# Zero-filling of the DRAM expert slots: which row ranges are cleared, and at what point of the schedule

A Trainium2 kernel in Tile, reviewed for correctness before it was run.

## The reference

~~~python
import numpy as np
import jax
import jax.numpy as jnp
def _softmax(x, axis=-1):
    return jax.nn.softmax(x, axis=axis)
def _gelu(x):
    return jax.nn.gelu(x, approximate=True)
def _silu(x):
    return jax.nn.silu(x)
def _sigmoid(x):
    return jax.nn.sigmoid(x)
def _layernorm(x, axis=-1, eps=1e-05):
    m = jnp.mean(x, axis=axis, keepdims=True)
    v = jnp.var(x, axis=axis, keepdims=True)
    return (x - m) / jnp.sqrt(v + eps)
def _scatter_add(tgt, idx, src, axis=0):
    return tgt.at[idx].add(src)
def _segment_sum(src, seg, n):
    return jax.ops.segment_sum(src, seg, n)
kernel_name = 'mk_macaron_d2_jaxref_r8_fcd4b0'
def setup_inputs(seed: int=0):
    np.random.seed(seed)
    _w = jnp.asarray
    def _L0_attn_setup():
        import jax, jax.numpy as jnp
        import numpy as np
        import math
        D_MODEL = 128
        N_HEADS = 16
        HEAD_DIM = D_MODEL // N_HEADS
        LAMBDA_INIT = 0.8 - 0.6 * math.exp(-0.3 * 0)
        EPS = 1e-06
        def _rope_cache(seq_len, head_dim, dtype):
            half = head_dim // 2
            inv_freq = 1.0 / 10000.0 ** (jnp.arange(half, dtype=jnp.float32) / max(half, 1))
            ang = jnp.arange(seq_len, dtype=jnp.float32)[:, None] * inv_freq[None, :]
            return (jnp.cos(ang).astype(dtype)[None, None], jnp.sin(ang).astype(dtype)[None, None])
        def _apply_rope(x, cos, sin):
            half = x.shape[-1] // 2
            x1, x2 = (x[..., :half], x[..., half:])
            return jnp.concatenate([x1 * cos - x2 * sin, x1 * sin + x2 * cos], axis=-1)
        key = jax.random.key(seed)
        ks = jax.random.split(key, 16)
        B, S, D = (2, 256, D_MODEL)
        s = 0.02
        return {'x': jax.random.normal(ks[0], (B, S, D), jnp.float32), 'Wq': jax.random.normal(ks[1], (2 * D, D), jnp.float32) * s, 'bq': jnp.zeros((2 * D,), jnp.float32), 'Wk': jax.random.normal(ks[2], (2 * D, D), jnp.float32) * s, 'bk': jnp.zeros((2 * D,), jnp.float32), 'Wv': jax.random.normal(ks[3], (D, D), jnp.float32) * s, 'bv': jnp.zeros((D,), jnp.float32), 'Wo': jax.random.normal(ks[4], (D, D), jnp.float32) * s, 'bo': jnp.zeros((D,), jnp.float32), 'head_norm_w': jnp.ones((N_HEADS, HEAD_DIM), jnp.float32), 'lq1': jax.random.normal(ks[5], (N_HEADS, HEAD_DIM), jnp.float32) * 0.1, 'lk1': jax.random.normal(ks[6], (N_HEADS, HEAD_DIM), jnp.float32) * 0.1, 'lq2': jax.random.normal(ks[7], (N_HEADS, HEAD_DIM), jnp.float32) * 0.1, 'lk2': jax.random.normal(ks[8], (N_HEADS, HEAD_DIM), jnp.float32) * 0.1}
    _L0_attn_in = _L0_attn_setup()
    def _L0_ffn_setup():
        import jax, jax.numpy as jnp
        import numpy as np
        D, H, E, K, S = (128, 256, 8, 2, 1)
        B, L = (4, 256)
        key = jax.random.key(seed)
        ks = jax.random.split(key, 9)
        std = 0.02
        return {'x': jax.random.normal(ks[0], (B, L, D), dtype=jnp.float32), 'router_w': jax.random.normal(ks[1], (E, D), dtype=jnp.float32) * std, 'experts_bias': jnp.zeros((E,), dtype=jnp.float32), 'w1': jax.random.normal(ks[2], (E, D, H), dtype=jnp.float32) * std, 'w3': jax.random.normal(ks[3], (E, D, H), dtype=jnp.float32) * std, 'w2': jax.random.normal(ks[4], (E, H, D), dtype=jnp.float32) * std, 'sw1': jax.random.normal(ks[5], (S, D, H), dtype=jnp.float32) * std, 'sw3': jax.random.normal(ks[6], (S, D, H), dtype=jnp.float32) * std, 'sw2': jax.random.normal(ks[7], (S, H, D), dtype=jnp.float32) * std}
    _L0_ffn_in = _L0_ffn_setup()
    def _L1_attn_setup():
        import jax, jax.numpy as jnp
        import numpy as np
        B, T, D, H = (4, 256, 128, 16)
        E = D // H
        DH = D // 4
        key = jax.random.key(seed)
        ks = jax.random.split(key, 9)
        s = D ** (-0.5)
        return {'x': jax.random.normal(ks[0], (B, T, D), jnp.float32), 'q_w': jax.random.normal(ks[1], (D, D), jnp.float32) * s, 'k_w': jax.random.normal(ks[2], (D, D), jnp.float32) * s, 'v_w': jax.random.normal(ks[3], (D, D), jnp.float32) * s, 'o_w': jax.random.normal(ks[4], (D, D), jnp.float32) * s, 'cs_w1': jax.random.normal(ks[5], (DH, D), jnp.float32) * s, 'cs_b1': jnp.zeros((DH,), jnp.float32), 'cs_w2': jax.random.normal(ks[6], (H, DH), jnp.float32) * DH ** (-0.5), 'cs_b2': jnp.zeros((H,), jnp.float32), 'decay_params': jax.random.normal(ks[7], (H, E), jnp.float32) + 3.0}
    _L1_attn_in = _L1_attn_setup()
    def _L1_ffn_setup():
        import jax, jax.numpy as jnp
        import numpy as np
        B, S, H, F, G = (8, 256, 128, 512, 128)
        EPS = 1e-05
        def _dequant(q, scales, g):
            K, N = q.shape
            w = (q.astype(jnp.float32) - 128.0).reshape(K // g, g, N) * scales[:, None, :]
            return w.reshape(K, N)
        key = jax.random.key(seed)
        ks = jax.random.split(key, 8)
        x = jax.random.normal(ks[0], (B, S, H), dtype=jnp.float32)
        ln_gamma = jnp.ones((H,), jnp.float32)
        ln_beta = jnp.zeros((H,), jnp.float32)
        fc1_q = jax.random.randint(ks[1], (H, F), 0, 32, dtype=jnp.int32)
        fc2_q = jax.random.randint(ks[2], (F, H), 0, 32, dtype=jnp.int32)
        fc1_scales = jax.random.uniform(ks[3], (H // G, F), jnp.float32) * 0.02 + 0.001
        fc2_scales = jax.random.uniform(ks[4], (F // G, H), jnp.float32) * 0.02 + 0.001
        fc1_bias = jax.random.normal(ks[5], (F,), jnp.float32) * 0.02
        fc2_bias = jax.random.normal(ks[6], (H,), jnp.float32) * 0.02
        return {'x': x, 'ln_gamma': ln_gamma, 'ln_beta': ln_beta, 'fc1_q': fc1_q, 'fc1_scales': fc1_scales, 'fc1_bias': fc1_bias, 'fc2_q': fc2_q, 'fc2_scales': fc2_scales, 'fc2_bias': fc2_bias}
    _L1_ffn_in = _L1_ffn_setup()
    _d = {'L0_attn_x': _L0_attn_in['x'], 'L0_attn_Wq': _L0_attn_in['Wq'], 'L0_attn_bq': _L0_attn_in['bq'], 'L0_attn_Wk': _L0_attn_in['Wk'], 'L0_attn_bk': _L0_attn_in['bk'], 'L0_attn_Wv': _L0_attn_in['Wv'], 'L0_attn_bv': _L0_attn_in['bv'], 'L0_attn_Wo': _L0_attn_in['Wo'], 'L0_attn_bo': _L0_attn_in['bo'], 'L0_attn_head_norm_w': _L0_attn_in['head_norm_w'], 'L0_attn_lq1': _L0_attn_in['lq1'], 'L0_attn_lk1': _L0_attn_in['lk1'], 'L0_attn_lq2': _L0_attn_in['lq2'], 'L0_attn_lk2': _L0_attn_in['lk2'], 'L0_ffn_router_w': _L0_ffn_in['router_w'], 'L0_ffn_experts_bias': _L0_ffn_in['experts_bias'], 'L0_ffn_w1': _L0_ffn_in['w1'], 'L0_ffn_w3': _L0_ffn_in['w3'], 'L0_ffn_w2': _L0_ffn_in['w2'], 'L0_ffn_sw1': _L0_ffn_in['sw1'], 'L0_ffn_sw3': _L0_ffn_in['sw3'], 'L0_ffn_sw2': _L0_ffn_in['sw2'], 'L1_attn_q_w': _L1_attn_in['q_w'], 'L1_attn_k_w': _L1_attn_in['k_w'], 'L1_attn_v_w': _L1_attn_in['v_w'], 'L1_attn_o_w': _L1_attn_in['o_w'], 'L1_attn_cs_w1': _L1_attn_in['cs_w1'], 'L1_attn_cs_b1': _L1_attn_in['cs_b1'], 'L1_attn_cs_w2': _L1_attn_in['cs_w2'], 'L1_attn_cs_b2': _L1_attn_in['cs_b2'], 'L1_attn_decay_params': _L1_attn_in['decay_params'], 'L1_ffn_ln_gamma': _L1_ffn_in['ln_gamma'], 'L1_ffn_ln_beta': _L1_ffn_in['ln_beta'], 'L1_ffn_fc1_q': _L1_ffn_in['fc1_q'], 'L1_ffn_fc1_scales': _L1_ffn_in['fc1_scales'], 'L1_ffn_fc1_bias': _L1_ffn_in['fc1_bias'], 'L1_ffn_fc2_q': _L1_ffn_in['fc2_q'], 'L1_ffn_fc2_scales': _L1_ffn_in['fc2_scales'], 'L1_ffn_fc2_bias': _L1_ffn_in['fc2_bias']}
    _x0 = _d['L0_attn_x']
    _d['L0_attn_x'] = jax.random.normal(jax.random.fold_in(jax.random.key(seed), 1), (16, 256, 128), dtype=_x0.dtype)
    del _x0
    return _d
def reference(L0_attn_x, L0_attn_Wq, L0_attn_bq, L0_attn_Wk, L0_attn_bk, L0_attn_Wv, L0_attn_bv, L0_attn_Wo, L0_attn_bo, L0_attn_head_norm_w, L0_attn_lq1, L0_attn_lk1, L0_attn_lq2, L0_attn_lk2, L0_ffn_router_w, L0_ffn_experts_bias, L0_ffn_w1, L0_ffn_w3, L0_ffn_w2, L0_ffn_sw1, L0_ffn_sw3, L0_ffn_sw2, L1_attn_q_w, L1_attn_k_w, L1_attn_v_w, L1_attn_o_w, L1_attn_cs_w1, L1_attn_cs_b1, L1_attn_cs_w2, L1_attn_cs_b2, L1_attn_decay_params, L1_ffn_ln_gamma, L1_ffn_ln_beta, L1_ffn_fc1_q, L1_ffn_fc1_scales, L1_ffn_fc1_bias, L1_ffn_fc2_q, L1_ffn_fc2_scales, L1_ffn_fc2_bias):
    def _L0_attn_ref(x, Wq, bq, Wk, bk, Wv, bv, Wo, bo, head_norm_w, lq1, lk1, lq2, lk2):
        import jax, jax.numpy as jnp
        import numpy as np
        import math
        D_MODEL = 128
        N_HEADS = 16
        HEAD_DIM = D_MODEL // N_HEADS
        LAMBDA_INIT = 0.8 - 0.6 * math.exp(-0.3 * 0)
        EPS = 1e-06
        def _rope_cache(seq_len, head_dim, dtype):
            half = head_dim // 2
            inv_freq = 1.0 / 10000.0 ** (jnp.arange(half, dtype=jnp.float32) / max(half, 1))
            ang = jnp.arange(seq_len, dtype=jnp.float32)[:, None] * inv_freq[None, :]
            return (jnp.cos(ang).astype(dtype)[None, None], jnp.sin(ang).astype(dtype)[None, None])
        def _apply_rope(x, cos, sin):
            half = x.shape[-1] // 2
            x1, x2 = (x[..., :half], x[..., half:])
            return jnp.concatenate([x1 * cos - x2 * sin, x1 * sin + x2 * cos], axis=-1)
        B, S, D = x.shape
        H, hd = (N_HEADS, HEAD_DIM)
        dtype = x.dtype
        q = (x @ Wq.T + bq).reshape(B, S, H, 2 * hd).transpose(0, 2, 1, 3)
        k = (x @ Wk.T + bk).reshape(B, S, H, 2 * hd).transpose(0, 2, 1, 3)
        v = (x @ Wv.T + bv).reshape(B, S, H, hd).transpose(0, 2, 1, 3)
        q1, q2 = (q[..., :hd], q[..., hd:])
        k1, k2 = (k[..., :hd], k[..., hd:])
        cos, sin = _rope_cache(S, hd, dtype)
        q1, q2 = (_apply_rope(q1, cos, sin), _apply_rope(q2, cos, sin))
        k1, k2 = (_apply_rope(k1, cos, sin), _apply_rope(k2, cos, sin))
        scale = 1.0 / math.sqrt(hd)
        s1 = jnp.einsum('bhqd,bhkd->bhqk', q1, k1) * scale
        s2 = jnp.einsum('bhqd,bhkd->bhqk', q2, k2) * scale
        causal = jnp.triu(jnp.ones((S, S), bool), k=1)
        neg = jnp.finfo(dtype).min
        s1 = jnp.where(causal, neg, s1)
        s2 = jnp.where(causal, neg, s2)
        a1 = jax.nn.softmax(s1, axis=-1)
        a2 = jax.nn.softmax(s2, axis=-1)
        lam = LAMBDA_INIT + jnp.exp(jnp.sum(lq1 * lk1, -1)) - jnp.exp(jnp.sum(lq2 * lk2, -1))
        attn = a1 - lam.astype(dtype)[None, :, None, None] * a2
        out = jnp.einsum('bhqk,bhkd->bhqd', attn, v)
        rms = jnp.mean(out * out, axis=-1, keepdims=True)
        out = out * jax.lax.rsqrt(rms + EPS)
        out = out * head_norm_w[None, :, None, :]
        out = out * (1.0 - LAMBDA_INIT)
        out = out.transpose(0, 2, 1, 3).reshape(B, S, D)
        return out @ Wo.T + bo
    def _L0_ffn_ref(x, router_w, experts_bias, w1, w3, w2, sw1, sw3, sw2):
        import jax, jax.numpy as jnp
        import numpy as np
        D, H, E, K, S = (128, 256, 8, 2, 1)
        B, L = (4, 256)
        b, l, d = x.shape
        xf = x.reshape(-1, d)
        sg = jnp.einsum('td,sdh->tsh', xf, sw1)
        su = jnp.einsum('td,sdh->tsh', xf, sw3)
        shared_out = jnp.einsum('tsh,shd->td', jax.nn.silu(sg) * su, sw2)
        logits = xf @ router_w.T + experts_bias
        rw, sel = jax.lax.top_k(logits, K)
        rw = jax.nn.softmax(rw.astype(jnp.float32), axis=-1).astype(x.dtype)
        cw = (jax.nn.one_hot(sel, E, dtype=x.dtype) * rw[..., None]).sum(axis=1)
        g = jnp.einsum('td,edh->teh', xf, w1)
        u = jnp.einsum('td,edh->teh', xf, w3)
        eo = jax.nn.silu(g) * u
        moe_out = jnp.einsum('te,teh,ehd->td', cw, eo, w2)
        return (moe_out + shared_out).reshape(b, l, d)
    def _L1_attn_ref(x, q_w, k_w, v_w, o_w, cs_w1, cs_b1, cs_w2, cs_b2, decay_params):
        import jax, jax.numpy as jnp
        import numpy as np
        B, T, D, H = (4, 256, 128, 16)
        E = D // H
        DH = D // 4
        Bx, Tx, Dx = x.shape
        q = (x @ q_w.T).reshape(Bx, Tx, H, E)
        k = (x @ k_w.T).reshape(Bx, Tx, H, E)
        v = (x @ v_w.T).reshape(Bx, Tx, H, E)
        lc = jax.nn.sigmoid(jnp.tanh(x @ cs_w1.T + cs_b1) @ cs_w2.T + cs_b2)
        base = jax.nn.sigmoid(decay_params)[None, None]
        lam = jnp.clip(base * (1.0 + 0.2 * lc[..., None]), 0.0, 0.9995)
        def step(state, inp):
            qt, kt, vt, dt = inp
            state = state * dt[..., None] + kt[..., None] * vt[:, :, None, :]
            out_t = jnp.einsum('bhe,bhef->bhf', qt, state)
            return (state, out_t)
        init = jnp.zeros((Bx, H, E, E), x.dtype)
        xs = (jnp.swapaxes(q, 0, 1), jnp.swapaxes(k, 0, 1), jnp.swapaxes(v, 0, 1), jnp.swapaxes(lam, 0, 1))
        _, ys = jax.lax.scan(step, init, xs)
        y = jnp.swapaxes(ys, 0, 1).reshape(Bx, Tx, Dx)
        return y @ o_w.T
    def _L1_ffn_ref(x, ln_gamma, ln_beta, fc1_q, fc1_scales, fc1_bias, fc2_q, fc2_scales, fc2_bias):
        import jax, jax.numpy as jnp
        import numpy as np
        B, S, H, F, G = (8, 256, 128, 512, 128)
        EPS = 1e-05
        def _dequant(q, scales, g):
            K, N = q.shape
            w = (q.astype(jnp.float32) - 128.0).reshape(K // g, g, N) * scales[:, None, :]
            return w.reshape(K, N)
        residual = x
        mu = jnp.mean(x, axis=-1, keepdims=True)
        var = jnp.mean(jnp.square(x - mu), axis=-1, keepdims=True)
        h = (x - mu) * jax.lax.rsqrt(var + EPS) * ln_gamma + ln_beta
        hf = h.reshape(-1, H)
        w1 = _dequant(fc1_q, fc1_scales, G)
        y = hf @ w1 + fc1_bias
        y = jax.nn.silu(y)
        w2 = _dequant(fc2_q, fc2_scales, G)
        z = y @ w2 + fc2_bias
        return residual + 0.5 * z.reshape(residual.shape)
    x = L0_attn_x
    x = x + 0.5 * _L0_ffn_ref(_layernorm(x, axis=-1), L0_ffn_router_w, L0_ffn_experts_bias, L0_ffn_w1, L0_ffn_w3, L0_ffn_w2, L0_ffn_sw1, L0_ffn_sw3, L0_ffn_sw2)
    x = x + _L0_attn_ref(_layernorm(x, axis=-1), L0_attn_Wq, L0_attn_bq, L0_attn_Wk, L0_attn_bk, L0_attn_Wv, L0_attn_bv, L0_attn_Wo, L0_attn_bo, L0_attn_head_norm_w, L0_attn_lq1, L0_attn_lk1, L0_attn_lq2, L0_attn_lk2)
    x = x + 0.5 * _L0_ffn_ref(_layernorm(x, axis=-1), L0_ffn_router_w, L0_ffn_experts_bias, L0_ffn_w1, L0_ffn_w3, L0_ffn_w2, L0_ffn_sw1, L0_ffn_sw3, L0_ffn_sw2)
    x = x + 0.5 * _L1_ffn_ref(_layernorm(x, axis=-1), L1_ffn_ln_gamma, L1_ffn_ln_beta, L1_ffn_fc1_q, L1_ffn_fc1_scales, L1_ffn_fc1_bias, L1_ffn_fc2_q, L1_ffn_fc2_scales, L1_ffn_fc2_bias)
    x = x + _L1_attn_ref(_layernorm(x, axis=-1), L1_attn_q_w, L1_attn_k_w, L1_attn_v_w, L1_attn_o_w, L1_attn_cs_w1, L1_attn_cs_b1, L1_attn_cs_w2, L1_attn_cs_b2, L1_attn_decay_params)
    x = x + 0.5 * _L1_ffn_ref(_layernorm(x, axis=-1), L1_ffn_ln_gamma, L1_ffn_ln_beta, L1_ffn_fc1_q, L1_ffn_fc1_scales, L1_ffn_fc1_bias, L1_ffn_fc2_q, L1_ffn_fc2_scales, L1_ffn_fc2_bias)
    return x
_drawn_inputs = setup_inputs
def setup_inputs(seed=0):
    import zlib
    import numpy as np
    out = dict(_drawn_inputs(seed))
    spreads = {'L0_attn_bq': (0.0, 0.8),
     'L0_attn_bk': (0.0, 0.8),
     'L0_attn_bv': (0.0, 0.1),
     'L0_attn_bo': (0.0, 0.1),
     'L0_attn_head_norm_w': (1.0, 0.2),
     'L0_ffn_experts_bias': (0.0, 0.8),
     'L1_attn_cs_b1': (0.0, 2.0),
     'L1_attn_cs_b2': (0.0, 0.78),
     'L1_ffn_ln_gamma': (1.0, 0.2),
     'L1_ffn_ln_beta': (0.0, 0.1)}
    factors = {'L0_attn_Wq': 8.0,
     'L0_attn_Wk': 8.0,
     'L0_attn_lq1': 8.0,
     'L0_attn_lk1': 8.0,
     'L0_attn_lq2': 8.0,
     'L0_attn_lk2': 8.0,
     'L0_ffn_router_w': 8.0,
     'L0_ffn_w1': 7.148,
     'L0_ffn_w3': 7.001,
     'L0_ffn_w2': 7.821,
     'L0_ffn_sw1': 4.877,
     'L0_ffn_sw3': 4.727,
     'L0_ffn_sw2': 5.048,
     'L1_attn_cs_w1': 3.302,
     'L1_ffn_fc1_bias': 64.0,
     'L1_ffn_fc2_bias': 64.0}
    for name, (base, spread) in spreads.items():
        noise = np.random.default_rng([zlib.crc32(name.encode()), seed]).standard_normal(out[name].shape)
        drawn = base * np.exp(spread * noise) if base else spread * noise
        out[name] = jnp.asarray(drawn.astype(out[name].dtype))
    for name, factor in factors.items():
        out[name] = (out[name] * factor).astype(out[name].dtype)
    return out
~~~

## The kernel before

This version produced NaN or inf:

~~~text
NonfiniteError: slots_xa1_110 has 14592 nan elements, 22.265625%
~~~

Parts that the change does not touch are left out, as marked.

~~~python
import math
from contextlib import ExitStack
import concourse.bass as bass
import concourse.tile as tile
from concourse import mybir
from concourse.masks import make_identity
from concourse._compat import with_exitstack
F32 = mybir.dt.float32
BF16 = mybir.dt.bfloat16
I32 = mybir.dt.int32
U32 = mybir.dt.uint32
AF = mybir.ActivationFunctionType
ALU = mybir.AluOpType
AX = mybir.AxisListType
PSUM = bass.MemoryType.PSUM
P = 128
B, S, D = 16, 256, 128
NBLK = 8
NT = 4
E = 8
HID = 256
H, HD = 16, 8
G = 2
NEG = -1.0e30
LN_EPS = 1e-5
LAMBDA_INIT = 0.8 - 0.6 * math.exp(-0.3 * 0)
GROUPS = {"a": [[0], [1], [2, 3], [4, 5], [6, 7]], "b": [[0, 1], [2, 3], [4, 5], [6], [7]]}
def slot_tiles(nt):
    return (2 * nt * P + E * (P - 1)) // P
ST_MAX = slot_tiles(2 * NT)
def bcast(ap, *lead):
    shape = list(ap.shape)
    for _ in lead:
# ... lines 34 to 61 left out
            t.started, t.gen = True, t.gen()
        try:
            cost = next(t.gen)
        except StopIteration:
            tasks.remove(t)
            self.done[t.name] = self.tick
            return 0.0
        if cost is None:
            t.paused = self.tick
            return 0.0
        return cost
    def gap(self, us, own=1, light=2):
        self.tick += 1
        for _ in range(own):
            us -= self.step("own") or 0.0
        for _ in range(light):
            us -= self.step("light") or 0.0
        while us > 0:
            cost = self.step("heavy")
            if cost is None:
                return
            us -= cost
    def until(self, *names):
        while any(n not in self.done for n in names):
            self.gap(1.5, own=1, light=2)
            assert self.tick < 100000, names
@with_exitstack
def block_kernel(ctx: ExitStack, tc: tile.TileContext, t_in: dict, out: bass.AP):
    nc = tc.nc
    ctx.enter_context(tc.manual_schedule())
    const = ctx.enter_context(tc.tile_pool(name="const", bufs=1))
    small = ctx.enter_context(tc.tile_pool(name="small", bufs=2))
    work = ctx.enter_context(tc.tile_pool(name="work", bufs=2))
    att = ctx.enter_context(tc.tile_pool(name="att", bufs=1))
    ps_s = ctx.enter_context(tc.tile_pool(name="ps_s", bufs=1, space=PSUM))
    ps = ctx.enter_context(tc.tile_pool(name="ps", bufs=4, space=PSUM))
    flow = Flow()
    def ctile(shape, name, dtype=F32):
        return const.tile(shape, dtype, name=name, tag=name)
    def bank(name):
        return ps.tile([P, 512], F32, name=name, tag="bank")
    def stile(shape, name, dtype=F32, bufs=None):
        return small.tile(shape, dtype, name=name, tag=name, **({"bufs": bufs} if bufs else {}))
    def to_all(src, n=P):
        return src.partition_broadcast(n)
    x_view = t_in["x"].rearrange("b s d -> (b s) d").rearrange(
        "(k t p) d -> k p t d", p=P, t=NT
    )
    o_view = out.rearrange("b s d -> (b s) d").rearrange("(k t p) d -> k p t d", p=P, t=NT)
    xs = [ctile([P, NT, D], f"x{k}") for k in range(NBLK)]
    rw, rb = ctile([P, E], "rw"), ctile([P, E], "rb")
    EW = 2 * HID + 2 * D
    wsh = ctile([P, EW], "wsh")
    def weights_of(dst, w1, w3, w2):
        nc.sync.dma_start(dst[:, 0:HID], w1)
        nc.sync.dma_start(dst[:, HID : 2 * HID], w3)
        nc.sync.dma_start(dst[:, 2 * HID :].rearrange("p (c d) -> p c d", c=2), w2)
    nc.sync.dma_start(xs[0], x_view[0])
    nc.sync.dma_start(rw, t_in["router_wT"])
    nc.sync.dma_start(rb, to_all(t_in["experts_bias"]))
    weights_of(wsh, t_in["sw1"][0], t_in["sw3"][0], t_in["sw2"][0].rearrange("(c p) d -> p c d", p=P))
    nc.sync.dma_start(xs[1], x_view[1])
    ident = ctile([P, P], "ident")
    make_identity(nc, ident)
    mhalf = ctile([P, 2 * H], "mhalf")
    nc.vector.memset(mhalf, -0.5)
    euler = ctile([P, 2 * NT], "euler")
    nc.vector.memset(euler, math.e)
    ones_f = ctile([P, E], "ones_f")
    nc.vector.memset(ones_f, 1.0)
    spacer = ctile([P, 1], "spacer")
    zero = ctile([P, D], "zero")
    nc.vector.memset(zero, 0.0)
    slots_x = {(w, i): tc.dram_tile([ST_MAX * P, D], F32, name=f"slots_x{w}{i}") for w in "ab" for i in range(2)}
    slots_y = {(w, i): tc.dram_tile([ST_MAX * P, D], F32, name=f"slots_y{w}{i}") for w in "ab" for i in range(2)}
    def clear(sx, n):
        nc.scalar.dma_start(sx[0 : n * P].rearrange("(p s) d -> p s d", p=P), bcast(zero, n))
    clear(slots_x["a", 0], slot_tiles(NT))
    iota8 = ctile([P, E], "iota8")
    for e in range(E):
        nc.vector.memset(iota8[:, e : e + 1], float(e))
    iota_s = ctile([P, ST_MAX], "iota_s")
    for s in range(ST_MAX):
        nc.vector.memset(iota_s[:, s : s + 1], float(s))
    full = ctile([P, 2 * NT], "full")
    for t in range(2 * NT):
        nc.vector.memset(full[:, t : t + 1], float(t * P))
    ones16 = ctile([P, P], "ones16", BF16)
    nc.gpsimd.memset(ones16, 1.0)
    before16 = ctile([P, P], "before16", BF16)
    nc.gpsimd.affine_select(
        out=before16, in_=ones16, compare_op=ALU.is_ge, fill=0.0,
        base=-1, pattern=[[1, P]], channel_multiplier=-1,
    )
    def rsqrt(dst, src, n):
        nc.gpsimd.tensor_tensor(dst, src, mhalf[:, :n], ALU.pow)
    def stats(src, nt, tag):
        st = stile([P, nt, 6], f"st{tag}")
        mv = stile([P, nt, 2], f"mv{tag}")
        for t in range(nt):
            nc.vector.bn_stats(st[:, t, :], src[:, t, :])
            nc.vector.bn_aggr(mv[:, t, :], st[:, t, :])
        rs = stile([P, nt], f"rs{tag}")
        nc.gpsimd.tensor_scalar(rs, mv[:, :, 1], LN_EPS, None, ALU.add)
        rsqrt(rs, rs, nt)
        return mv, rs
    def shifted(mv, rs, nt, tag):
        nm = stile([P, nt], f"nm{tag}")
        nc.gpsimd.tensor_tensor(nm, mv[:, :, 0], rs, ALU.mult)
        nc.gpsimd.tensor_scalar(nm, nm, -1.0, None, ALU.mult)
        return nm
    def normalise(dst, src, rs, nm, nt):
        for t in range(nt):
            nc.scalar.activation(
                dst[:, t, :], src[:, t, :], AF.Identity, bias=nm[:, t : t + 1], scale=rs[:, t : t + 1]
            )
    def transposed(src, nt, name):
        pt = bank(name)
        for t in range(nt):
            nc.tensor.transpose(pt[:, t * P : (t + 1) * P], src[:, t, :], ident)
        return pt
    def mm(dst, lhsT, rhs, start=True, stop=True):
        nc.tensor.matmul(dst, lhsT, rhs, start=start, stop=stop)
    R = {}
    def route(w, j):
        blocks = GROUPS[w][j]
        nt = NT * len(blocks)
        r = R[w, j] = {"xT": []}
        r["xn"] = xn = work.tile([P, 2 * NT, D], F32, name="xng", tag="xng", bufs=1)
        r["lg"] = lg = stile([P, 2 * NT, E], "lg")
        for i, k in enumerate(blocks):
            xk = xn[:, i * NT : (i + 1) * NT, :]
            mv, rs = stats(xs[k], NT, "4")
            yield 0.0
            nm = shifted(mv, rs, NT, "4")
            yield None
            normalise(xk, xs[k], rs, nm, NT)
            yield None
            pt = transposed(xk, NT, "ptx")
            xT = work.tile([P, NT * P], F32, name="xT", tag="xT", bufs=3)
            nc.scalar.copy(xT, pt)
            r["xT"].append(xT)
            yield 0.45
            pr = bank("pr")
            for t in range(NT):
                mm(pr[:, t * E : (t + 1) * E], xT[:, t * P : (t + 1) * P], rw)
            nc.vector.tensor_tensor(
                lg[:, i * NT : (i + 1) * NT, :], pr[:, 0 : NT * E].rearrange("p (t e) -> p t e", e=E),
                bcast(rb, NT), ALU.add,
            )
            yield 0.9
        r["mx"] = mx = stile([P, 2 * NT, E], "mx")
        r["ix"] = ix = stile([P, 2 * NT, E], "ix", U32)
# ... lines 215 to 219 left out
    def send(w, j):
        r = R[w, j]
        nt = NT * len(GROUPS[w][j])
        st = slot_tiles(nt)
        ixf = stile([P, 2, nt], f"ixf{nt}")
        nc.vector.tensor_copy(ixf, r["ix"][:, 0:nt, 0:2].rearrange("p t j -> p j t"))
        one = stile([P, 2 * nt, E], f"one{nt}", bufs=1)
        nc.vector.tensor_tensor(
            one, bcast(iota8, 2 * nt), bcast_last(ixf.rearrange("p j t -> p (j t)"), E), ALU.is_equal
        )
        both = stile([P, nt + 1, E], f"both{nt}", BF16, bufs=1)
# ... lines 231 to 235 left out
        for t in range(nt):
            nc.tensor.matmul(
                pk[:, t + 1 :, :], ones16, bcast(both[:, t, :], nt - t),
                start=False, stop=(t == nt - 1), skip_group_check=True,
            )
# ... lines 241 to 243 left out
        gt = stile([P, E, nt], f"gt{nt}", bufs=1)
        nc.vector.tensor_tensor(gt, bcast_last(rk[:, nt, :], nt), bcast(full[:, 0:nt], E), ALU.is_gt)
        cnt = stile([P, E], "cnt")
        nc.vector.tensor_reduce(cnt, gt, AX.X, ALU.add)
# ... lines 248 to 252 left out
        nc.vector.scalar_tensor_tensor(
            at, bcast(first, nt), float(P), rk[:, 0:nt, :], ALU.mult, ALU.add
        )
        yield 0.0
        pa = stile([P, 2, nt * E], f"pa{nt}", bufs=1)
        nc.vector.tensor_tensor(
            pa, one.rearrange("p (j t) e -> p j (t e)", j=2),
            bcast(at.rearrange("p t e -> p (t e)"), 2), ALU.mult,
        )
        pf = stile([P, 2 * nt], f"pf{nt}")
# ... lines 263 to 266 left out
        le = stile([P, st, E], f"le{nt}", bufs=1)
        nc.vector.tensor_tensor(le, bcast(end, st), bcast_last(iota_s[:, 0:st], E), ALU.is_le)
        ef = stile([P, st], f"ef{nt}")
        nc.vector.tensor_reduce(ef, le, AX.X, ALU.add)
        r["eo"] = eo = stile([P, ST_MAX], "eo", I32, bufs=3)
        nc.vector.tensor_scalar(eo[:, 0:st], ef, float(E - 1), None, ALU.min)
        yield 0.0
        sx = slots_x[w, j % 2]
        key = f"scatter{w}{j}"
        for t in range(nt):
            for i in range(2):
                ins = nc.gpsimd.indirect_dma_start(
                    sx, bass.IndirectOffsetOnAxis(ap=pos[:, i * nt + t : i * nt + t + 1], axis=0),
                    r["xn"][:, t, :], None,
                )
# ... lines 282 to 296 left out
    def gated(pg, pu, n, tag):
        th = work.tile([P, n], F32, name=f"th{tag}", tag=f"th{tag}")
        nc.scalar.activation(th, pg, AF.Tanh, scale=0.5)
        ga = work.tile([P, n], F32, name=f"ga{tag}", tag=f"ga{tag}", bufs=1)
        nc.vector.scalar_tensor_tensor(ga, th, 1.0, pg, ALU.add, ALU.mult)
        h = work.tile([P, n], F32, name=f"h{tag}", tag=f"h{tag}", bufs=4)
# ... lines 303 to 328 left out
    def experts(w, j):
        r = R[w, j]
        st = slot_tiles(NT * len(GROUPS[w][j]))
        sx = slots_x[w, j % 2].rearrange("(s p) d -> p s d", p=P)
        sy = slots_y[w, j % 2].rearrange("(s p) d -> p s d", p=P)
        w1v, w3v = (t_in[n].rearrange("e p h -> p e h") for n in ("w1", "w3"))
        w2v = t_in["w2"].rearrange("e (c p) d -> p e c d", p=P)
        xg, xT, wst, hs, ys = {}, {}, {}, {}, {}
        def fetch(q):
            n = min(4, st - 4 * q)
            xg[q] = work.tile([P, 4, D], F32, name="xg", tag="xg")
            nc.sync.dma_start(xg[q][:, 0:n, :], sx[:, 4 * q : 4 * q + n, :])
        def turn(q):
            n = min(4, st - 4 * q)
            pt = transposed(xg[q], n, "ptg")
            xT[q] = work.tile([P, 4 * P], F32, name="xTg", tag="xTg")
            nc.scalar.copy(xT[q][:, 0 : n * P], pt[:, 0 : n * P])
        def stage(s):
# ... lines 347 to 350 left out
            wst[s] = work.tile([P, EW], F32, name="wst", tag="wst", bufs=3)
# ... lines 352 to 361 left out
        def down(s):
            i = s % 4
            if i == 0:
                ys[s // 4] = work.tile([P, 4, D], F32, name="y", tag="y")
# ... lines 366 to 397 left out
    def collect(w, j):
# ... lines 399 to 401 left out
        for t in range(nt + 1):
            if t < nt:
                yt = work.tile([P, 2, D], F32, name="yt", tag="yt")
# ... lines 405 to 424 left out
    qpad = [att.tile([P, 2, 4, 4, G, 16], F32, name=f"qpad{s}", tag=f"qpad{s}") for s in range(2)]
    kpad = [att.tile([P, 4, 4, G, 16], F32, name=f"kpad{i}", tag=f"kpad{i}") for i in range(2)]
    vaug = [att.tile([P, 2, H, 32], F32, name=f"vaug{s}", tag=f"vaug{s}") for s in range(2)]
    def attention_loads():
# ... lines 429 to 437 left out
        for n in ("lq1", "lk1", "lq2", "lk2"):
            lqk[n] = work.tile([P, H, HD], F32, name=n, tag="y")
# ... lines 440 to 470 left out
    Q = {}
    def project(b):
# ... lines 473 to 475 left out
        xn = att.tile([P, 2, D], F32, name="xna", tag="xna")
        nm = shifted(mv, rs, 2, "2")
        yield 0.0
        normalise(xn, xb, rs, nm, 2)
        nc.gpsimd.tensor_tensor(xb, xb, bcast(bo, 2), ALU.add)
        yield 0.0
        pt = transposed(xn, 2, "pta")
        xT = att.tile([P, 2 * P], F32, name="xTa", tag="xTa")
# ... lines 484 to 486 left out
        for i in range(2):
            pq = bank("pq")
            mm(pq, xT[:, i * P : (i + 1) * P], wqkv[:, 0:512])
            qk = att.tile([P, 64, 2, HD // 2], F32, name="qk", tag="qk")
            nc.vector.tensor_tensor(qk.rearrange("p n a d -> p (n a d)"), pq, bqkv[:, 0:512], ALU.add)
            rb_ = att.tile([P, 64, 2, HD // 2], F32, name="rbt", tag="rbt")
            for a in range(2):
                nc.gpsimd.tensor_tensor(
                    rb_[:, :, a, :], qk[:, :, 1 - a, :], bcast(sin4[:, i, a, :], 64), ALU.mult
                )
            ra = att.tile([P, 64, HD], F32, name="ra", tag="ra")
            nc.vector.tensor_tensor(
                ra, qk.rearrange("p n a d -> p n (a d)"), bcast(cos8[:, i, :], 64), ALU.mult
            )
            yield 0.9
# ... lines 502 to 513 left out
        nc.vector.tensor_tensor(
            va[:, :, :, 0:HD], pv[:, 0 : 2 * D].rearrange("p (i h d) -> p i h d", i=2, d=HD),
            bcast(bqkv[:, 512:640].rearrange("p (h d) -> p h d", d=HD), 2), ALU.add,
        )
        yield 0.45
        qT = att.tile([P, 4, 2 * P], F32, name="qT", tag="qT", bufs=2)
        kT = att.tile([P, 4, G, 2, P], F32, name="kT", tag="kT", bufs=2)
# ... lines 521 to 540 left out
    def scores():
        return ps_s.tile([P, 4, 512], F32, name="scores", tag="s")
# ... lines 543 to 564 left out
    def with_maxima(b, T):
# ... lines 566 to 570 left out
        qm = att.tile([P, 2 * P], F32, name="qm", tag="qm", bufs=2)
        nc.vector.tensor_copy(qm, pt[:, 0 : 2 * P])
        return qm
    def weights(b, T, kt, qm):
# ... lines 575 to 589 left out
        ex = att.tile([P, 4, G * nq], F32, name="ex", tag=f"ex{kt}")
        nc.scalar.activation(ex, s[:, :, 0 : G * nq], AF.Exp, scale=1.0 / math.sqrt(HD))
        return ex
    def values(b, T, exs):
        pav = bank("pav").rearrange("p (g n) -> p g n", g=G)
        for kt in range(2):
            for m in range(4):
                nc.tensor.matmul(
                    pav[32 * m : 32 * m + 32, :, kt * P :], vaug[b % 2][:, kt, 4 * T + m, :],
                    exs[kt][:, m, :], start=(kt == 0), stop=(kt == 1), skip_group_check=True,
                )
        av = att.tile([P, G, 2, P], F32, name="av", tag="av")
        nc.scalar.copy(av.rearrange("p g i n -> p g (i n)"), pav)
        return av
    def by_token(T, av, oall):
        pt = bank("pto")
        for j in range(4):
            nc.tensor.transpose(pt[:, j * P : (j + 1) * P], av[:, j // 2, j % 2, :], ident)
        nc.vector.tensor_copy(
            oall.rearrange("p g i h d -> p (g i) h d")[:, :, 4 * T : 4 * T + 4, :],
            pt.rearrange("p (j m d) -> p j m d", j=4, d=32)[:, :, :, 0 : HD + 1],
        )
    def output(b, oall):
        acc = oall.rearrange("p g i h d -> p (g i h) d")
        rec = stile([P, G, 2, H], "rec")
        rf = rec.rearrange("p g i h -> p (g i h)")
        nc.vector.reciprocal(rf, acc[:, :, HD])
        nc.vector.tensor_tensor(rec[:, 1], rec[:, 1], bcast(nlam, 2), ALU.mult)
        yield 0.0
        tt = att.tile([P, G, 2 * H, HD], F32, name="tt", tag="tt")
        nc.vector.tensor_tensor(
            tt.rearrange("p g n d -> p (g n) d"), acc[:, :, 0:HD], bcast_last(rf, HD), ALU.mult
        )
        oo = att.tile([P, 2 * H, HD], F32, name="oo", tag="oo")
        nc.vector.tensor_tensor(oo, tt[:, 0], tt[:, 1], ALU.add)
        sq = att.tile([P, 2 * H, HD], F32, name="sq", tag="sq")
        nc.gpsimd.tensor_tensor(sq, oo, oo, ALU.mult)
        yield 0.0
        ss = stile([P, 2 * H], "ss")
        nc.vector.tensor_reduce(ss, sq, AX.X, ALU.add)
        nc.vector.tensor_scalar(ss, ss, 1.0 / HD, 1e-6, ALU.mult, ALU.add)
        rr = stile([P, 2 * H], "rr")
        rsqrt(rr, ss, 2 * H)
        yield 0.0
        yield 0.0
        nc.vector.tensor_tensor(oo, oo, bcast_last(rr, HD), ALU.mult)
        on = att.tile([P, 2, D], F32, name="on", tag="xna")
        nc.gpsimd.tensor_tensor(
            on, oo.rearrange("p (i h) d -> p i (h d)", i=2), bcast(hnw, 2), ALU.mult
        )
        yield 0.0
        pt = transposed(on, 2, "pton")
        oT = att.tile([P, 2 * P], F32, name="oT", tag="xTa")
        nc.scalar.copy(oT, pt[:, 0 : 2 * P])
        yield 0.22
        py = bank("py")
        for i in range(2):
            mm(py[:, i * D : (i + 1) * D], oT[:, i * P : (i + 1) * P], wo)
        xb = xs[b // 2][:, 2 * (b % 2) : 2 * (b % 2) + 2, :]
        nc.vector.tensor_tensor(xb, py[:, 0 : 2 * D].rearrange("p (i d) -> p i d", i=2), xb, ALU.add)
        yield 0.45
    f1b, f1h = ctile([P, 4], "f1b"), ctile([P, 4], "f1h")
    f2bq, lng, lnb = ctile([P, D], "f2bq"), ctile([P, 1], "lng"), ctile([P, 1], "lnb")
    fw1, fw2 = ctile([P, 512], "fw1"), ctile([P, 4, D], "fw2")
    qw, kw = ctile([P, D], "qw"), ctile([P, D], "kw")
    c1w, c1b = ctile([P, 32], "c1w"), ctile([32, 1], "c1b")
    c2r, c2h = ctile([32, H, HD], "c2r"), ctile([P, 1], "c2h")
    base, base11 = ctile([P, 1], "base"), ctile([P, 1], "base11")
    vrep = ctile([P, HD, H, HD], "vrep")
    owr = ctile([P, HD, D], "owr")
    def late_loads():
        f1q = work.tile([P, 512], I32, name="f1q", tag="kv")
        f1s = work.tile([P, 512], F32, name="f1s", tag="sf")
        f2q = work.tile([P, 4, D], I32, name="f2q", tag="kv")
        f2s = work.tile([P, 4, D], F32, name="f2s", tag="sf")
        for k in range(2, NBLK):
            nc.sync.dma_start(xs[k], x_view[k])
            yield None
        clear(slots_x["a", 1], ST_MAX)
        yield None
        clear(slots_x["a", 0], ST_MAX)
        yield None
        nc.sync.dma_start(f1q, t_in["fc1_q"])
        nc.sync.dma_start(f1s, to_all(t_in["fc1_scales"].rearrange("g n -> (g n)")))
        yield None
        nc.sync.dma_start(f2q, t_in["fc2_q"].rearrange("(c p) n -> p c n", p=P))
        nc.sync.dma_start(
            f2s, to_all(t_in["fc2_scales"].rearrange("g n -> (g n)")).rearrange("p (g n) -> p g n", g=4)
        )
        yield None
        nc.sync.dma_start(f1b, t_in["fc1_biasT"])
        nc.sync.dma_start(f2bq, to_all(t_in["fc2_bias"]))
        nc.sync.dma_start(lng, t_in["ln_gamma"].unsqueeze(1))
        nc.sync.dma_start(lnb, t_in["ln_beta"].unsqueeze(1))
        yield None
        nc.vector.scalar_tensor_tensor(fw1, f1q, -128.0, f1s, ALU.add, ALU.mult)
        yield None
        nc.vector.scalar_tensor_tensor(fw2, f2q, -128.0, f2s, ALU.add, ALU.mult)
        yield None
        nc.vector.tensor_scalar(f2bq, f2bq, 0.25, None, ALU.mult)
        nc.vector.tensor_scalar(f1h, f1b, 0.5, None, ALU.mult)
        yield None
        nc.sync.dma_start(qw, t_in["q_wT"])
        nc.sync.dma_start(kw, t_in["k_wT"])
        vw = ctile([P, D], "vw")
        nc.sync.dma_start(vw, t_in["v_wT"])
        yield None
        nc.sync.dma_start(c1w, t_in["cs_w1T"])
        nc.sync.dma_start(c1b, t_in["cs_b1"].unsqueeze(1))
        c2w = stile([32, H], "c2w", bufs=1)
        nc.sync.dma_start(c2w, t_in["cs_w2T"])
        yield None
        nc.sync.dma_start(base, t_in["decay_params"].rearrange("h e -> (h e)").unsqueeze(1))
        ow_heads = t_in["o_wT"].rearrange("(h f) o -> h f o", f=HD)
        for h in range(H):
            nc.sync.dma_start(owr[h * HD : (h + 1) * HD], ow_heads[h].partition_broadcast(HD))
            nc.sync.dma_start(
                c2h[h * HD : (h + 1) * HD], t_in["cs_b2"][h : h + 1].partition_broadcast(HD)
            )
            yield None
        for w in "ab":
            for i in range(2):
                if w == "b":
                    clear(slots_x[w, i], ST_MAX)
                    yield None
        for f in range(HD):
            nc.gpsimd.tensor_copy(
                vrep[:, f], bcast_last(vw.rearrange("p (h f) -> p h f", f=HD)[:, :, f], HD)
            )
            yield None
        nc.gpsimd.tensor_copy(c2r, bcast_last(c2w, HD))
        nc.vector.tensor_scalar(c2h, c2h, 0.5, None, ALU.mult)
        nc.scalar.activation(base11, base, AF.Tanh, scale=0.5)
        nc.vector.tensor_scalar(base, base11, 1.0, 0.05, ALU.add, ALU.mult)
        nc.vector.tensor_scalar(base11, base11, 1.0, 0.55, ALU.add, ALU.mult)
    V = {}
    def quant_prep(v, k):
        x = xs[k]
        mv, rs = stats(x, NT, "4")
        yield 0.0
        nm = shifted(mv, rs, NT, "4")
        t1, t2 = stile([P, NT], "t1"), stile([P, NT], "t2")
        nc.gpsimd.tensor_tensor(t1, mv[:, :, 1], rs, ALU.mult)
        nc.gpsimd.tensor_tensor(t1, t1, rs, ALU.mult)
        nc.gpsimd.tensor_scalar(t1, t1, LN_EPS, None, ALU.add)
        rsqrt(t1, t1, NT)
        nc.gpsimd.tensor_tensor(t2, nm, t1, ALU.mult)
        nc.gpsimd.tensor_tensor(t1, rs, t1, ALU.mult)
        yield None
        xn = work.tile([P, NT, D], F32, name="n2", tag="xn", bufs=1)
        normalise(xn, x, t1, t2, NT)
        nc.gpsimd.tensor_scalar(rs, rs, 0.5, 1.0, ALU.mult, ALU.add)
        nc.gpsimd.tensor_scalar(nm, nm, 0.5, None, ALU.mult)
        for t in range(NT):
            nc.gpsimd.tensor_scalar(
                x[:, t, :], x[:, t, :], rs[:, t : t + 1], nm[:, t : t + 1], ALU.mult, ALU.add
            )
        nc.gpsimd.tensor_tensor(x, x, bcast(f2bq, NT), ALU.add)
        yield None
        pt = transposed(xn, NT, "ptq2")
        V[v, k] = hT = work.tile([P, NT * P], F32, name="hTq", tag="xT", bufs=3)
        nc.scalar.activation(hT, pt, AF.Identity, bias=lnb, scale=lng)
        yield 0.45
    def quant_main(v, k, last):
        x, hT = xs[k], V[v, k]
        yT = []
        for c in range(4):
            ph = bank("phq")
            mm(ph, fw1[:, c * P : (c + 1) * P], hT)
            th = work.tile([P, NT * P], F32, name="thq", tag="th5")
            nc.scalar.activation(th, ph, AF.Tanh, bias=f1h[:, c : c + 1], scale=0.5)
            zb = work.tile([P, NT * P], F32, name="zb", tag="ga5", bufs=1)
            nc.scalar.activation(zb, ph, AF.Identity, bias=f1b[:, c : c + 1])
            y = work.tile([P, NT * P], F32, name="yq", tag="h5", bufs=4)
            nc.vector.scalar_tensor_tensor(y, th, 1.0, zb, ALU.add, ALU.mult)
            yT.append(y)
            yield 0.9
        yield None
        for t in range(NT):
            po = bank("poq")
            for c in range(4):
                mm(po[:, 0:D], yT[c][:, t * P : (t + 1) * P], fw2[:, c, :], c == 0, c == 3)
            nc.vector.scalar_tensor_tensor(x[:, t, :], po[:, 0:D], 0.125, x[:, t, :], ALU.mult, ALU.add)
            yield 0.9
        if last:
            nc.sync.dma_start(o_view[k], x)
    N = NT * P
    def linear_prep(k):
        mv, rs = stats(xs[k], NT, "4")
        yield 0.0
        nm = shifted(mv, rs, NT, "4")
        yield None
        xn = work.tile([P, NT, D], F32, name="xnl", tag="xn", bufs=1)
        normalise(xn, xs[k], rs, nm, NT)
        yield None
        pt = transposed(xn, NT, "ptl")
        V["l", k] = xT = work.tile([P, N], F32, name="xTl", tag="xT", bufs=3)
        nc.scalar.copy(xT, pt)
        yield 0.45
    def linear_main(k):
        x, xT = xs[k], V["l", k]
        def big(name, **kw):
            return work.tile([P, N], F32, name=name, tag="h5", bufs=4)
        pc = bank("pc")
        mm(pc[0:32, :], c1w, xT)
        th = work.tile([32, N], F32, name="thl", tag="th5")
        nc.scalar.activation(th, pc[0:32, :], AF.Tanh, bias=c1b)
        yield 0.9
        pk = bank("pkl")
        mm(pk, kw, xT)
        kT = big("kTl")
        nc.scalar.copy(kT, pk)
        yield 0.9
        pl = bank("pl")
        mm(pl, c2r.rearrange("p h e -> p (h e)"), th)
        lam = big("lam")
        nc.scalar.activation(lam, pl, AF.Tanh, bias=c2h, scale=0.5)
        yield 0.9
        pq = bank("pql")
        mm(pq, qw, xT)
        qT = big("qTl")
        nc.scalar.copy(qT, pq)
        nc.vector.tensor_scalar(lam, lam, base, base11, ALU.mult, ALU.add)
        nc.vector.tensor_scalar(lam, lam, 0.0, 0.9995, ALU.max, ALU.min)
        nc.vector.memset(lam.rearrange("p (b s) -> p b s", b=2)[:, :, 0:1], 0.0)
        yield 0.9
        for half in range(2):
            qs = work.tile([P, HD // 2, N], F32, name="qs", tag="qs", bufs=1)
            for i in range(HD // 2):
                f = half * (HD // 2) + i
                pv = bank("pvl")
                mm(pv, vrep[:, f].rearrange("p h e -> p (h e)"), xT)
                kv = work.tile([P, N], F32, name="kv", tag="kv")
                nc.vector.tensor_tensor(kv, pv, kT, ALU.mult)
                sf = work.tile([P, N], F32, name="sf", tag="sf")
                nc.vector.tensor_tensor_scan(sf, lam, kv, 0.0, ALU.mult, ALU.add)
                nc.gpsimd.tensor_tensor(qs[:, i, :], sf, qT, ALU.mult)
                yield 0.9
            yield None
            for t in range(NT):
                po = bank("pol")
                for i in range(HD // 2):
                    mm(
                        po[:, 0:D], qs[:, i, t * P : (t + 1) * P],
                        owr[:, half * (HD // 2) + i, :], i == 0, i == HD // 2 - 1,
                    )
                nc.vector.tensor_tensor(x[:, t, :], po[:, 0:D], x[:, t, :], ALU.add)
                yield 0.9
    def mixture(w, j, slot=-1, after=()):
        n = f"{w}{j}"
        flow.add("light", f"route {n}", lambda: route(w, j), slot=slot, after=after)
        flow.add("light", f"send {n}", lambda: send(w, j), after=(f"route {n}",))
        flow.add("heavy", f"shared {n}", lambda: shared(w, j), after=(f"route {n}",), rest=1)
        flow.add("heavy", f"experts {n}", lambda: experts(w, j), after=(f"send {n}",), rest=2)
        flow.add("light", f"collect {n}", lambda: collect(w, j), after=(f"experts {n}", f"shared {n}"), rest=2)
    def tail(blocks, before):
        for k in blocks:
            flow.add("light", f"qa prep {k}", lambda k=k: quant_prep("a", k), after=(before,), rest=1)
        for k in blocks:
            flow.add("light", f"l prep {k}", lambda k=k: linear_prep(k), after=(f"qa {k}",), rest=1)
        for k in blocks:
            flow.add("light", f"qb prep {k}", lambda k=k: quant_prep("b", k), after=(f"l {k}",), rest=1)
        for k in blocks:
            flow.add("heavy", f"qa {k}", lambda k=k: quant_main("a", k, False), after=(f"qa prep {k}",), rest=1)
        for k in blocks:
            flow.add("heavy", f"l {k}", lambda k=k: linear_main(k), after=(f"l prep {k}",), rest=1)
        for k in blocks:
            flow.add("heavy", f"qb {k}", lambda k=k: quant_main("b", k, True), after=(f"qb prep {k}",), rest=1)
    mixture("a", 0)
    flow.until("send a0")
    attention_consts()
    flow.add("light", "attention loads", attention_loads)
    mixture("a", 1)
    flow.add("light", "late loads", late_loads)
    flow.until("collect a0", "attention loads")
    mixture("a", 2)
    mixture("a", 3, slot=12)
    mixture("b", 0, after=("output 3",))
    tail([0, 1], "collect b0")
    mixture("a", 4, slot=26)
    mixture("b", 1, after=("output 7",))
    tail([2, 3], "collect b1")
    mixture("b", 2, after=("output 11",))
    tail([4, 5], "collect b2")
    mixture("b", 3, after=("output 13",))
    tail([6], "collect b3")
    mixture("b", 4, after=("output 15",))
    tail([7], "collect b4")
    block_group = {k: j for j, blocks in enumerate(GROUPS["a"]) for k in blocks}
    def begin(b):
        flow.until(f"collect a{block_group[b // 2]}")
        flow.add("own", f"project {b}", lambda: project(b))
    groups = [(b, T) for b in range(B) for T in range(4)]
    begin(0)
    flow.until("project 0")
    for i in range(2):
        row_maxima(0, 0, i)
        flow.gap(2.0)
    qm = with_maxima(0, 0)
    oall, behind = {}, None
    def rate(n):
        return 7.0 if n < 4 else 5.0 if n < 24 else 9.5
    def finish(b, T, exs):
        av = values(b, T, exs)
        yield
        if T == 0:
            oall[b] = att.tile([P, G, 2, H, HD + 1], F32, name="oall", tag="oall", bufs=2)
        by_token(T, av, oall[b])
        if T == 3:
            flow.add("own", f"output {b}", lambda: output(b, oall[b]))
        yield
    for n, (b, T) in enumerate(groups):
        flow.slot = n
        us = rate(n)
        ahead = groups[n + 1] if n + 1 < len(groups) else None
        if T == 0 and b + 1 < B:
            begin(b + 1)
        if T == 3 and ahead:
            flow.until(f"project {b + 1}")
        if ahead:
            row_maxima(*ahead, 0)
        if behind:
            next(behind)
        flow.gap(0.15 * us)
        e0 = weights(b, T, 0, qm)
        if behind:
            next(behind)
        flow.gap(0.3 * us)
        if ahead:
            row_maxima(*ahead, 1)
        flow.gap(0.35 * us)
        e1 = weights(b, T, 1, qm)
        if ahead:
            qm = with_maxima(*ahead)
        flow.gap(0.2 * us)
        behind = finish(b, T, (e0, e1))
    next(behind)
    flow.gap(1.0)
    next(behind)
    flow.slot = len(groups)
    flow.until(*[t.name for lane in flow.lanes.values() for t in lane])
_OUT = ((B, S, D), "float32")
def _rope_tables():
    import numpy as np
    half = HD // 2
    inv = (np.float32(1.0) / np.float32(10000.0) ** (np.arange(half, dtype=np.float32) / np.float32(half))).astype(np.float32)
# ... lines 936 to 941 left out
def kernel(**inputs):
# ... lines 943 to 945 left out
    a = {k: np.asarray(v) for k, v in inputs.items()}
    t0 = {k[len("L0_attn_"):]: v for k, v in a.items() if k.startswith("L0_attn_")}
    f0 = {k[len("L0_ffn_"):]: v for k, v in a.items() if k.startswith("L0_ffn_")}
    t1 = {k[len("L1_attn_"):]: v for k, v in a.items() if k.startswith("L1_attn_")}
    f1 = {k[len("L1_ffn_"):]: v for k, v in a.items() if k.startswith("L1_ffn_")}
    cos8, sin4 = _rope_tables()
    arrays = {
        "x": t0["x"],
        "WqkvT": np.concatenate([t0["Wq"].T, t0["Wk"].T, t0["Wv"].T], axis=1),
        "bqkv": np.concatenate([t0["bq"], t0["bk"], t0["bv"]]),
        "WoT": t0["Wo"].T,
        "bo": t0["bo"],
        "head_norm_w": t0["head_norm_w"],
        "lq1": t0["lq1"], "lk1": t0["lk1"], "lq2": t0["lq2"], "lk2": t0["lk2"],
        "cos8": cos8, "sin4": sin4,
        "router_wT": f0["router_w"].T,
        "experts_bias": f0["experts_bias"],
        "w1": f0["w1"], "w3": f0["w3"], "w2": f0["w2"],
        "sw1": f0["sw1"], "sw3": f0["sw3"], "sw2": f0["sw2"],
        "q_wT": t1["q_w"].T, "k_wT": t1["k_w"].T, "v_wT": t1["v_w"].T, "o_wT": t1["o_w"].T,
        "cs_w1T": t1["cs_w1"].T, "cs_b1": t1["cs_b1"],
        "cs_w2T": t1["cs_w2"].T, "cs_b2": t1["cs_b2"],
        "decay_params": t1["decay_params"],
        "ln_gamma": f1["ln_gamma"], "ln_beta": f1["ln_beta"],
        "fc1_q": f1["fc1_q"], "fc1_scales": f1["fc1_scales"],
# ... lines 971 to 975 left out
    for name, v in arrays.items():
        v = np.ascontiguousarray(v)
        in_map[f"in_{name}_dram"] = v
        t_in[name] = nc.dram_tensor(
            f"in_{name}_dram", v.shape, mybir.dt.from_np(v.dtype), kind="ExternalInput"
        ).ap()
    out = nc.dram_tensor("out_0_dram", _OUT[0], F32, kind="ExternalOutput").ap()
# ... lines 983 to 987 left out
~~~

## The change

The expert mixture scatters tokens into DRAM slot buffers and later reads whole 128-row tiles, padding rows included, so every row must hold a finite value before it is read. The change gives `clear` a tile range. The first 15 tiles of both "a" buffers are zeroed early, just before the one-block groups that use them. The remaining 8 tiles are zeroed from the background loads, in time for the first two-block groups, without touching rows already in use. The "b" buffers are still cleared whole, later on.

~~~diff
--- before.py
+++ after.py
@@ -133,11 +133,14 @@
     zero = ctile([P, D], "zero")
     nc.vector.memset(zero, 0.0)
     slots_x = {(w, i): tc.dram_tile([ST_MAX * P, D], F32, name=f"slots_x{w}{i}") for w in "ab" for i in range(2)}
     slots_y = {(w, i): tc.dram_tile([ST_MAX * P, D], F32, name=f"slots_y{w}{i}") for w in "ab" for i in range(2)}
-    def clear(sx, n):
-        nc.scalar.dma_start(sx[0 : n * P].rearrange("(p s) d -> p s d", p=P), bcast(zero, n))
-    clear(slots_x["a", 0], slot_tiles(NT))
+    def clear(sx, t0, t1):
+        nc.scalar.dma_start(
+            sx[t0 * P : t1 * P].rearrange("(p s) d -> p s d", p=P), bcast(zero, t1 - t0)
+        )
+    ST_MIN = slot_tiles(NT)
+    clear(slots_x["a", 0], 0, ST_MIN)
     iota8 = ctile([P, E], "iota8")
     for e in range(E):
         nc.vector.memset(iota8[:, e : e + 1], float(e))
     iota_s = ctile([P, ST_MAX], "iota_s")
@@ -664,12 +667,11 @@
         f2s = work.tile([P, 4, D], F32, name="f2s", tag="sf")
         for k in range(2, NBLK):
             nc.sync.dma_start(xs[k], x_view[k])
             yield None
-        clear(slots_x["a", 1], ST_MAX)
-        yield None
-        clear(slots_x["a", 0], ST_MAX)
-        yield None
+        for i in range(2):
+            clear(slots_x["a", i], ST_MIN, ST_MAX)
+            yield None
         nc.sync.dma_start(f1q, t_in["fc1_q"])
         nc.sync.dma_start(f1s, to_all(t_in["fc1_scales"].rearrange("g n -> (g n)")))
         yield None
         nc.sync.dma_start(f2q, t_in["fc2_q"].rearrange("(c p) n -> p c n", p=P))
@@ -706,13 +708,11 @@
             nc.sync.dma_start(
                 c2h[h * HD : (h + 1) * HD], t_in["cs_b2"][h : h + 1].partition_broadcast(HD)
             )
             yield None
-        for w in "ab":
-            for i in range(2):
-                if w == "b":
-                    clear(slots_x[w, i], ST_MAX)
-                    yield None
+        for i in range(2):
+            clear(slots_x["b", i], 0, ST_MAX)
+            yield None
         for f in range(HD):
             nc.gpsimd.tensor_copy(
                 vrep[:, f], bcast_last(vw.rearrange("p (h f) -> p h f", f=HD)[:, :, f], HD)
             )
@@ -856,8 +856,9 @@
         for k in blocks:
             flow.add("heavy", f"qb {k}", lambda k=k: quant_main("b", k, True), after=(f"qb prep {k}",), rest=1)
     mixture("a", 0)
     flow.until("send a0")
+    clear(slots_x["a", 1], 0, ST_MIN)
     attention_consts()
     flow.add("light", "attention loads", attention_loads)
     mixture("a", 1)
     flow.add("light", "late loads", late_loads)
~~~

## The check

The check is the build for the chip, then a run in the instruction-level simulator with its race detector on. The run must end, and the outputs must be finite and agree with the reference within bounds. The ways it can end:

A. it passes
B. a data race: two accesses to the same memory (SBUF, PSUM or DRAM) that nothing orders, a PSUM bank conflict among them
C. a semaphore race: a wait that different increments can meet, or an increment or clear that is not ordered with a wait and can change what the wait sees
D. deadlock or hang: instructions wait on each other for ever, whether the build finds the cycle, the simulator stops, or the run times out
E. NaN or inf turns up in an output or on the way
F. wrong values: finite, but they differ from the reference by more than the check allows
G. a read of memory that was never written or still holds another tile's data, or an access out of bounds
H. the build refuses the kernel: no space, an operand or instruction that the hardware rules do not allow, or a check of the builder such as low-precision accumulation
I. the chip stops the program with an error

## The review, before the run

**Sizes.** `slot_tiles(4)` = (1024 + 1016)//128 = 15, which is `ST_MIN`. `slot_tiles(8)` = 3064//128 = 23, which is `ST_MAX`. Groups a0 and a1 hold one block and read 15 tiles of slots a/0 and a/1. Groups a2 and a4 reuse a/0 and a3 reuses a/1, with 23 tiles. In "b", b0 to b2 need 23 tiles, b3 and b4 need 15.

**The reported NaN.** 14592 elements are 22.27% of 65536, one `fetch` of `[128, 4, 128]`. So 114 rows of four a/1 tiles were padding read before any clear. The old a/1 clear sat behind six yields of `late loads`, and `experts a1` fetched first. The old full clear of a/0 could also have zeroed rows that `experts a0` still needed.

**a/1, tiles 0 to 14.** `clear(slots_x["a", 1], 0, ST_MIN)` now stands in straight-line code after `flow.until("send a0")` and before `mixture("a", 1)`. It therefore precedes every a1 scatter and fetch in program order. The scatter names the whole `sx`, so the overlapping DMA writes are ordered by tracked dependencies, as for a0. For q = 3, n is 3, so `fetch` stops at tile 14. Closed.

**Tiles 15 to 22.** The late clears cover rows 1920 to 2943. The a0 and a1 scatters and fetches stay below row 1920, so a late clear cannot wipe live data even if it comes after `send a1`.

**Late clears against a2.** This place deserves the least trust, since part of `Flow` is not shown. If the clear came after a2's scatter it would zero tokens; if after its fetch, NaN would return. `late loads` is added before `mixture("a", 2)`, which waits for `collect a0`. With lanes served in list order, `late loads` outranks `route a2`. It reaches both clears within eight resumptions. `route a2` yields five times per block over two blocks, then `send a2` yields more before scattering. Served in list order, `late loads` gets there first. Group a3 waits for slot 12, far later.

**Stale rows.** When a2 reuses a/0, padding holds old a0 rows or zeros. Both are finite, and `collect` gathers only rows named by `pos`.

**"b" buffers.** Two full clears in the same order and with the same yields as before. They come about 32 resumptions into `late loads`, while `mixture("b", 0)` waits for `output 3`. Safe.

**Schedule shape.** The yield count of `late loads` is unchanged: two for "a", two for "b". Emission order differs only in the clear DMAs, so the slot allocation that already built is undisturbed.

**Deadlock.** A late clear on the ACT queue may wait for scatters issued earlier. Those need only earlier ACT work, so no cycle arises.

**Shapes.** For 15 to 23 the destination is `(p s) d` with s = 8, giving `[128, 8, 128]`. `bcast(zero, 8)` matches. Source and destination are both F32, on an HWDGE queue, and a repeated source is allowed. The destination names each element once. `zero` is memset before the first clear.

**slots_y.** It is never cleared and a0 fills only 15 tiles, but the gather rows lie inside those. This holds if the simulator judges only the gathered rows.

**Numerics.** No arithmetic changed. Later mixtures and tails were not necessarily exercised by the failing run, so a latent fault there is the main remaining doubt.

Chances: A 0.76, B 0.05, C 0.01, D 0.02, E 0.06, F 0.06, G 0.02, H 0.01, I 0.01.

Forecast: A

## The result

The version passed the check.

## Why

**The failure before.** The earlier run stopped on `slots_xa1_110 has 14592 nan elements, 22.265625%`. That fraction gives 65536 elements, the size of one four-tile `fetch`, and 14592 is exactly 114 rows of 128. Whole padding rows of slots a/1 were read before anything had written them. The old clear of a/1 stood after six `yield None` steps of `late loads`, and that task was added after `mixture("a", 1)`. The change touches only the clears, and the check now passes.

**Tiles 0 to 14 of a/1.** `clear(slots_x["a", 1], 0, ST_MIN)` is straight-line code ahead of `mixture("a", 1)`. The generators of a1 cannot start before they are added, so every a1 scatter and fetch comes later in program order. Group a1 holds one block, `slot_tiles(4)` is 15, and `fetch` stops at tile 14, so the cleared range is the range read. Had the call stood after `flow.until("collect a0", "attention loads")`, a1 could have run inside that wait and met unwritten rows again.

**Late clears against a0 and a1.** `clear(slots_x["a", i], ST_MIN, ST_MAX)` covers rows 1920 to 2943. Groups a0 and a1 use rows 0 to 1919 only, so the late clear has no bytes in common with them and may fall anywhere relative to their work. A start of 0 instead of `ST_MIN` would bring back the old hazard for a/0: a zeroing issued after `send a0` while `experts a0` might still fetch. That hazard was never isolated by a run.

**Late clears against a2 and a3.** These groups need 23 tiles. Both clears come on the seventh and eighth resumptions of `late loads`, which is added before `flow.until("collect a0", "attention loads")`; `mixture("a", 2)` follows that wait, and `mixture("a", 3, slot=12)` carries a later slot. The scheduler's choice of task is partly left out, so reading alone does not finish this proof. The run does much of it. A two-block group routes 8 × 128 × 2 = 2048 rows and only 1920 fit below tile 15, so at least 128 routed rows lie in the late range. A clear between scatter and fetch would have lost them, and a clear after the fetch would have left unwritten padding to read as NaN.

**Clear against scatter.** The clear goes out on the ACT queue and the scatter on the GpSimd queue, and both write the same DRAM rows. No queue order joins them, so the order must come from waits, whether derived from the tracked accesses to `sx` or added in lines left out. The race detector reported nothing. The lines after the scatter are left out, so the mechanism itself is not shown.

**Layout.** `clear` views rows as `(p s) d` and `fetch` as `(s p) d`. Both views of a whole-tile interval name the same set of rows, so the different order does no harm to a fill with zeros.

**"b" and reuse.** The "b" clears keep their place and their two yields. When a/0 is used again by a2, its padding holds old rows or zeros, all finite, and the passing outputs show that nothing wrong was collected.

**Not settled.** How many ticks separate the late clears from the scatters of a2 is not shown. Neither is whether the old full clear of a/0 would have damaged a0.

## On a chip

The clear and the scatter write the same DRAM rows from two queues, and the DMA page states that only the first DMA's completed semaphore orders a dependent one, so a chip run depends on the waits that the simulator accepted. The late clears also rest on emission order, which the code fixes at build time and which does not change on the chip. Nothing shown is a chip run.

## The review in hindsight

The forecast was right. The deciding step was to turn the tile counts into row ranges: 15 tiles for a0 and a1, 23 for a2, so that "a late clear cannot wipe live data". Decoding the old NaN count as 114 whole rows of one `fetch` fixed the cause before the change was judged.

The weakest step was "With lanes served in list order, `late loads` outranks `route a2`". It rests on scheduler lines that are left out, and the review said so by naming this the place that deserves the least trust. One further count was within reach: 2048 routed rows against 1920 early rows means at least 128 must lie in the late range, so a clear issued between scatter and fetch would have zeroed routed rows, which the comparison with the reference is there to find.

"The scatter names the whole `sx`, so the overlapping DMA writes are ordered" was treated as closed, although the lines that follow the scatter are left out. The clean race report bears out that the writes are ordered, but does not show by what means.

## What to carry to other kernels

When a buffer is filled only in part by a scatter and then read in whole tiles, count the rows that each user reads, place an initialising write of those rows ahead of the scatter in program order, and check that a completion wait orders the scatter and the reads after it. When one initialisation is split or delayed, check that the late part shares no rows with work already in flight, and that it precedes the first user of the larger range. A NaN count that divides exactly by the row length is a reason to check for whole unwritten rows first, although arithmetic can also spoil a whole row.
